# A change to a kernel

A Trainium2 kernel in raw Bass for eight cores. Each change is traced through the code before it is run; then its result is given, and at the end why.

## The inputs

From the reference program:

~~~python
kernel_name = 'mk_dlrm_tower_d1_rec_r8_d5b4e5'
~~~

The reference program's inputs, by name, type and shape, before any split over the cores:

~~~text
dense_ctx: float32 [2048, 16]
ids: int32 [2048, 32]
tbl_0: float32 [1000, 32]
tbl_1: float32 [1000, 32]
tbl_2: float32 [1000, 32]
tbl_3: float32 [125000, 32]
tbl_4: float32 [1000, 32]
tbl_5: float32 [125000, 32]
tbl_6: float32 [1000, 32]
tbl_7: float32 [12500, 32]
tbl_8: float32 [1000, 32]
tbl_9: float32 [125000, 32]
tbl_10: float32 [12500, 32]
tbl_11: float32 [12500, 32]
tbl_12: float32 [125000, 32]
tbl_13: float32 [1000, 32]
tbl_14: float32 [12500, 32]
tbl_15: float32 [125000, 32]
tbl_16: float32 [125000, 32]
tbl_17: float32 [12500, 32]
tbl_18: float32 [1250, 32]
tbl_19: float32 [125000, 32]
tbl_20: float32 [1250, 32]
tbl_21: float32 [12500, 32]
tbl_22: float32 [12500, 32]
tbl_23: float32 [1000, 32]
tbl_24: float32 [1250, 32]
tbl_25: float32 [1250, 32]
tbl_26: float32 [1000, 32]
tbl_27: float32 [1250, 32]
tbl_28: float32 [1000, 32]
tbl_29: float32 [1000, 32]
tbl_30: float32 [1250, 32]
tbl_31: float32 [1000, 32]
W_top1: float32 [145, 512]
b_top1: float32 [512]
W_top2: float32 [512, 256]
b_top2: float32 [256]
W_top3: float32 [256, 1]
L0_rec_W0: float32 [128, 1024]
L0_rec_b0: float32 [128]
L0_rec_W1: float32 [128, 2048]
L0_rec_b1: float32 [128]
L0_rec_W2: float32 [1, 2048]
L0_rec_b2: float32 [1]
~~~

## The kernel

This version passes the check below. Parts that the changes do not touch are left out, as marked.

~~~python
import numpy as np
import concourse.bass as bass
from concourse import mybir
from contextlib import ExitStack
F32 = mybir.dt.float32
F32R = mybir.dt.float32r
I32 = mybir.dt.int32
ALU = mybir.AluOpType
ACT = mybir.ActivationFunctionType
AX = mybir.AxisListType
CORES = 8
B, F, D = 2048 // CORES, 32, 32
O = 128
H = O // 2
DENSE, HID1, HID2 = 16, 512, 256
T = 512
SB = T // D
NQ = B // SB
QUAD = 4
NK = NQ // QUAD
REP = 128 // F
ROT_PAIRS = F // REP // 2
GATHERS = SB * F // 128
SHIFT_S, SHIFT_HALF = 4, F // 2
SHIFT0 = [t % 4 + SHIFT_HALF * (t // 4) for t in range(2 * ROT_PAIRS)]
ROT = 2 * ROT_PAIRS
W0_TILES, W1_TILES, W2_TILES = 4, 16, QUAD
W1_SPLIT = W1_TILES // 2 + 2
AHEAD = 2
STREAM = [("L1", 0, 0), ("L1", 0, 1), ("L1", 1, 0), ("L1", 1, 1), ("L0", 0, 0), ("L1", 2, 0), ("L1", 2, 1), ("L0", 1, 0),
          ("L1", 3, 0), ("L1", 3, 1)]
def forms_of(entry):
    kind, u, half = entry
    return "split" if kind == "L1" and half == 1 and u >= 1 else "whole"
P_RING, PART_RING = 8, 4
X_RING, XG_RING, XQ_RING, XREP_RING, DIRECT_RING = 3, 4, 3, 2, 3
LOW_BACK = 2
AT_Z0, AT_Z1 = 3, 6
AT_H1LO, AT_DIRECT = 7, 7
AT_V = 7
AT_X_MAIN = 9
Z2_PRODUCT, Z2_SUM, Z2_OUT = (1, 3), (1, 5), (1, 6)
WARM_UP = 10
TOP_LOAD_STEP = 2
XS_AT = {0: [3], 1: [6], 3: [8], 4: [9], 5: [10, 11], 6: [12], 7: [13], 8: [14], 9: [15]}
XS_LATE = {0: [4, 5], 1: [7]}
XQ_AT = {1: [0, 1, 2, 3, 4, 5], 2: [6, 7], 4: [8], 5: [9], 6: [10, 11], 7: [12], 8: [13], 9: [14], 10: [15]}
def gather_after(q, g):
    if q < QUAD:
        return None if q < 3 else 1 + g // 2
    n = (q - QUAD) * GATHERS + g
    return 2 + 7 * n // 8 if q < 2 * QUAD else 20 + 2 * (n - QUAD * GATHERS)
TO_HID1, TO_HID2, TO_Y = [(13, 9), (14, 1), (14, 2), (14, 3)], (15, 3), (15, 5)
HID1_OUT, HID2_OUT, Y_OUT = {(14, 3): (0, 1), (14, 7): (2, 3)}, (15, 6), (15, 7)
MLP_BLOCKS = [(0, 3 * QUAD * SB), (3 * QUAD * SB, B)]
LAST_B = MLP_BLOCKS[-1][1] - MLP_BLOCKS[-1][0]
class Slot:
    def __init__(self, entry, step, at):
        (self.kind, self.u, self.half), maker = entry
        self.split = maker == "split"
        self.step, self.at = step, at
        self.q = step + AHEAD if self.kind == "L0" else step
def all_slots():
    layer0, layer1 = ([k for k in STREAM if k[0] == kind] for kind in ("L0", "L1"))
    slots = [Slot((e, forms_of(e)), step, i) for step in range(-AHEAD, 0) for i, e in enumerate(layer0)]
    for q in range(NQ):
        stream = STREAM if q + AHEAD < NQ else layer1
        slots += [Slot((e, forms_of(e)), q, at) for at, e in enumerate(stream)]
    part = 0
    for n, x in enumerate(slots):
        x.n = n + 1
        part += x.split
        x.part = part
    return slots
SLOTS = all_slots()
STEPS = {q: [x for x in SLOTS if x.step == q] for q in range(-AHEAD, NQ)}
PARTS = [x for x in SLOTS if x.split]
FIRST_L1 = next(x.n for x in SLOTS if x.kind == "L1")
def slot_of(kind, q, u, half=0):
    return next(x for x in SLOTS if (x.kind, x.q, x.u, x.half) == (kind, q, u, half))
def last_of(kind, q):
    return [x for x in SLOTS if (x.kind, x.q) == (kind, q)][-1]
def windows(xs, q, first, rows):
    return bass.AP(tensor=xs.tensor, offset=xs.offset + (2 * F * q + first) * T,
                   ap=[[T, F], [SHIFT_S * T, REP], [1, rows * T]])
def scratch_rows(xs, q, n):
    return bass.AP(tensor=xs.tensor, offset=xs.offset + 2 * F * q * T + GATHERS * D * n,
                   ap=[[T, F], [F * T, 2], [1, GATHERS * D]])
def px_unit(q):
    return q if q < QUAD else QUAD - 1 + q // QUAD
def last_chunk(unit):
    return unit if unit < QUAD else QUAD * (unit - QUAD + 2) - 1
PX_AT = {(0, 6): 2, (1, 6): 3, **{(QUAD * k - AHEAD, 8): QUAD - 1 + k for k in range(1, NK)}}
def build(nc, table, ids, dense_ctx, w0_d, w0x_d, w1_d, w2_d, bias_d, ones_d,
          W_top1, b_top1, W_top2, b_top2, W_top3, out):
    ctx = ExitStack()
    with ctx:
        def sb(name, shape, dt=F32):
            return ctx.enter_context(nc.sbuf_tensor(name, shape, dt))
        def ps(name, shape):
            return ctx.enter_context(nc.psum_tensor(name, shape, F32))
        def sem(name):
            return ctx.enter_context(nc.semaphore(name))
        xs = nc.dram_tensor("x_scratch", (NQ, 2 * F, T), F32).ap()
        ids_t = sb("ids_t", [128, NQ * GATHERS + 1], I32)
        idx, base = ids_t[:, 0:NQ * GATHERS], ids_t[:, NQ * GATHERS:NQ * GATHERS + 1]
        XG = sb("XG", [128, XG_RING, GATHERS * D])
        XQ, XQrot = sb("XQ", [128, XQ_RING, T]), sb("XQrot", [128, T])
        xrep = sb("xrep", [128, XREP_RING, T])
        xrot = sb("xrot", [128, X_RING, ROT, T])
        hT_rows = sb("hT_rows", [128, T])
        hT = hT_rows[0:H, :]
        hrep = sb("hrep", [128, 2, 2, T])
        P = sb("P", [128, P_RING, 2, T])
        Phi, Plo = sb("Phi", [128, PART_RING, 2, T], F32R), sb("Plo", [128, PART_RING, 2, T], F32R)
        PX = sb("PX", [128, T])
# ... lines 117 to 121 left out
        ones = sb("ones", [128, QUAD])
        z2m = sb("z2m", [128, NK, QUAD, SB // REP, REP])
        feat = sb("feat", [128, B])
        w0x = sb("w0x", [128, 2, 4, 128])
        w0x_sum, w0x_low = sb("w0x_sum", [128, 4, 128]), sb("w0x_low", [128, 2, 128])
        W0xhi, W0xmix = sb("W0xhi", [128, 4, 128], F32R), sb("W0xmix", [128, 2, 128], F32R)
        W0f, W1f = sb("W0f", [128, W0_TILES, 128]), sb("W1f", [128, W1_TILES, 128])
# ... lines 129 to 131 left out
        bias = sb("bias", [128, 3])
# ... lines 133 to 139 left out
        ones_row, y_last = sb("ones_row", [1, LAST_B]), sb("y_last", [LAST_B, 1])
        bt2_row, wt3_row = (w0x[0:n, r, 0:2, :].rearrange("p q n -> p (q n)") for r, n in ((0, 1), (1, LAST_B)))
        y, hid2_last = xrep[0:1, 0, 0:MLP_BLOCKS[0][1]], xrep[0:LAST_B, 1, 0:HID2]
        w0a, w0b = (hid1[:, 2 * n:2 * n + 2, :].rearrange("p k n -> p (k n)").rearrange("p (t n) -> p t n", n=128)
                    for n in range(2))
        w2 = hid2[:, :, :].rearrange("p k n -> p (k n)").rearrange("p (t n) -> p t n", n=128)
        pz0, pz1, pV = ps("pz0", [128, 2, T]), ps("pz1", [128, 2, T]), ps("pV", [128, 2, T])
        pM = ps("pM", [128, 2, T])
        idx_loaded, idx_ready = sem("idx_loaded"), sem("idx_ready")
        w0_loaded, w0x_loaded, w2_loaded, bias_loaded = (sem("w0_loaded"), sem("w0x_loaded"), sem("w2_loaded"),
                                                         sem("bias_loaded"))
        top_loaded, w1f_loaded = sem("top_loaded"), sem("w1f_loaded")
        w2f_loaded = sem("w2f_loaded")
        w0_sum, w_hi, w_low_rows, w_lo, z2m_zero = (sem("w0_sum"), sem("w_hi"), sem("w_low_rows"), sem("w_lo"),
                                                    sem("z2m_zero"))
        xg_gathered = [sem(f"xg_gathered{r}") for r in range(XG_RING)]
        xs_written = [sem(f"xs_written{r}") for r in range(XG_RING)]
        xq_loaded = [sem(f"xq_loaded{r}") for r in range(XQ_RING)]
        xqrot_loaded = sem("xqrot_loaded")
        xrep_loaded = [sem(f"xrep_loaded{r}") for r in range(XREP_RING)]
        early_loaded = [sem(f"early_loaded{r}") for r in range(X_RING)]
        across_loaded = [sem(f"across_loaded{q}") for q in range(AHEAD)]
        late_loaded = [sem(f"late_loaded{r}") for r in range(X_RING)]
        h_made = sem("h_made")
        h_loaded = [sem(f"h_loaded{r}") for r in range(2)]
        made = sem("made")
        hi_ready, lo_ready, main_done = sem("hi_ready"), sem("lo_ready"), sem("main_done")
        px_made, pxhi_ready, pxlo_ready = sem("px_made"), sem("pxhi_ready"), sem("pxlo_ready")
# ... lines 168 to 175 left out
        TOP_LOADS = 10
        def gathered(q):
            return xg_gathered[q % XG_RING], 16 * GATHERS * (q // XG_RING + 1)
        def written(q):
            return xs_written[q % XG_RING], 16 * REP * (q // XG_RING + 1)
        def write_scratch(engine, q, parts):
            engine.wait_ge(*gathered(q))
            for n in parts:
                engine.dma_start(scratch_rows(xs, q, n), XG[F * n:F * n + F, q % XG_RING, :].unsqueeze(1)
                                 .broadcast_to([F, 2, GATHERS * D])).then_inc(xs_written[q % XG_RING], 16)
        def turn(q, ring):
            return 16 * (q // ring + 1)
        def hid1_psum(blk, m):
            first, end = MLP_BLOCKS[blk]
            n = end - first
            if blk == 0:
                return pM[:, m // 2, n * (m % 2):n * (m % 2) + n]
            return pM[:, m, 0:n] if m < 2 else pz0[:, m % 2, 0:n]
        block = ctx.enter_context(nc.Block())
        @block.sync
        def _(sp):
            def load_xrep(q):
                if q >= XREP_RING:
                    sp.wait_ge(made, last_of("L0", q - XREP_RING).n)
                    if q - XREP_RING < QUAD:
                        sp.wait_ge(px_made, q - XREP_RING + 1)
                sp.wait_ge(*written(q))
                sp.dma_start(xrep[:, q % XREP_RING, :], xs[q, 0:F, :].unsqueeze(1).broadcast_to([F, REP, T])
                             ).then_inc(xrep_loaded[q % XREP_RING], 16)
            def load_early(q):
                if q >= X_RING:
                    sp.wait_ge(made, slot_of("L1", q - X_RING, 1, 1).n)
                sp.wait_ge(*written(q))
                sp.dma_start(xrot[:, q % X_RING, 0:ROT // 2, :].rearrange("p r t -> p (r t)"),
                             windows(xs, q, SHIFT0[0], ROT // 2)).then_inc(early_loaded[q % X_RING], 16)
            def load_across(q):
                sp.wait_ge(*written(q))
                sp.dma_start(xrot[:, q % X_RING, ROT // 2, :], windows(xs, q, SHIFT0[ROT // 2], 1)).then_inc(across_loaded[q], 16)
            def load_late(q):
                if q >= X_RING:
                    sp.wait_ge(made, last_of("L1", q - X_RING).n)
                    if q - X_RING < QUAD:
                        sp.wait_ge(px_made, q - X_RING + 1)
                sp.wait_ge(*written(q))
                first = ROT // 2 + (q < AHEAD)
                sp.dma_start(xrot[:, q % X_RING, first:ROT, :].rearrange("p r t -> p (r t)"),
                             windows(xs, q, SHIFT0[first], ROT - first)).then_inc(late_loaded[q % X_RING], 16)
            def load_xq(q):
                k, c = divmod(q, QUAD)
                rows = slice(F * c, F * c + F)
                if k >= XQ_RING:
                    sp.wait_ge(q_done, k - XQ_RING + 1)
                sp.wait_ge(*written(q))
                sp.dma_start(XQ[rows, k % XQ_RING, :], xs[q, 0:F, :]).then_inc(xq_loaded[k % XQ_RING], 16)
                if k >= 1:
                    if k >= 2:
                        sp.wait_ge(px_made, QUAD + k - 1)
                    sp.dma_start(XQrot[rows, :], xs[q, F // 2:F // 2 + F, :]).then_inc(xqrot_loaded, 16)
            def load_top(n):
                to, of = [(wt1[:, :], W_top1[0:128, :]),
                          (wtz[:, :], W_top1[128:129, :].broadcast_to([128, HID1])),
                          (wtd, W_top1[129:129 + DENSE, :]),
                          (denseT, dense_ctx),
                          (wt2[:, :, :], W_top2.rearrange("(k p) n -> p k n", p=128)),
                          (wt3[:, :, :], W_top3.rearrange("(k p) n -> p k n", p=128)),
                          (bt1[:, :], b_top1.rearrange("(m p) -> p m", p=128)),
                          (bt2[:, :], b_top2.rearrange("(m p) -> p m", p=128)),
                          (bt2_row, b_top2.rearrange("(o n) -> o n", o=1)),
                          (wt3_row, W_top3.rearrange("n o -> o n").broadcast_to([LAST_B, HID2]))][n]
                sp.dma_start(to, of, allow_slow_non_contiguous=True).then_inc(top_loaded, 16)
            sp.dma_start(ids_t[:, :], ids).then_inc(idx_loaded, 16)
            write_scratch(sp, 0, range(REP // 2))
            for q in range(AHEAD):
                load_xrep(q)
                load_early(q)
                load_across(q)
            load_late(0)
            write_scratch(sp, 2, range(REP))
            load_late(1)
            load_xrep(2)
            load_early(2)
            load_late(2)
            for q in range(NQ):
                for c in XS_AT.get(q, []):
                    write_scratch(sp, c, range(REP))
                for c in XQ_AT.get(q, []):
                    load_xq(c)
                if q + X_RING < NQ:
# ... lines 264 to 269 left out
                if 0 <= q - TOP_LOAD_STEP < TOP_LOADS:
                    load_top(q - TOP_LOAD_STEP)
            sp.wait_ge(y_copied, 1)
            sp.dma_start(out[0:MLP_BLOCKS[0][1], :].rearrange("n o -> o n"), y).then_inc(stored, 16)
            sp.wait_ge(y_ready, 1)
            sp.dma_start(out[MLP_BLOCKS[1][0]:B, :], y_last[:, :]).then_inc(stored, 16)
            sp.wait_ge(stored, 16 * len(MLP_BLOCKS))
        @block.gpsimd
        def _(pool):
            def gather(q, g):
                if q >= XG_RING and g == 0:
                    pool.wait_ge(*written(q - XG_RING))
                after = gather_after(q, g)
                if after is not None:
                    pool.wait_ge(made, after)
                n = q * GATHERS + g
                nc.gpsimd.indirect_dma_start(XG[:, q % XG_RING, D * g:D * g + D], None, table,
                                             bass.IndirectOffsetOnAxis(ap=idx[:, n:n + 1], axis=0)
                                             ).then_inc(xg_gathered[q % XG_RING], 16)
            pool.wait_ge(idx_ready, 1)
            for q in range(NQ):
                for g in range(GATHERS):
                    gather(q, g)
        @block.vector
        def _(dve):
            def product(x):
                ring = x.n - 1
                if ring >= P_RING:
                    before = SLOTS[ring - P_RING]
                    if before.split:
                        dve.wait_ge(lo_ready, before.part)
                    else:
                        dve.wait_ge(main_done, before.n)
                pair = xrot[:, x.q % X_RING, 2 * x.u:2 * x.u + 2, :]
                if 2 * x.u < ROT // 2:
                    dve.wait_ge(early_loaded[x.q % X_RING], turn(x.q, X_RING))
                else:
                    dve.wait_ge(late_loaded[x.q % X_RING], turn(x.q, X_RING))
                    if x.q < AHEAD:
                        dve.wait_ge(across_loaded[x.q], 16)
                if x.kind == "L1":
                    dve.wait_ge(h_loaded[x.q % 2], 32 * (x.q // 2 + 1))
                    other = hrep[:, x.q % 2, x.half, :]
                else:
                    dve.wait_ge(xrep_loaded[x.q % XREP_RING], turn(x.q, XREP_RING))
                    other = xrep[:, x.q % XREP_RING, :]
                nc.vector.tensor_tensor(P[:, ring % P_RING, :, :], pair,
                                        other.unsqueeze(1).broadcast_to([128, 2, T]), ALU.mult).then_inc(made, 1)
            def low_part(x):
                if not x.split:
                    return
                dve.wait_ge(hi_ready, x.part)
                whole = P[:, (x.n - 1) % P_RING, :, :]
                r = (x.part - 1) % PART_RING
                nc.vector.tensor_tensor(Plo[:, r, :, :], whole, Phi[:, r, :, :].bitcast(F32),
                                        ALU.subtract).then_inc(lo_ready, 1)
            def px_product(unit):
                if unit >= 1:
                    dve.wait_ge(pxlo_ready, unit)
                if unit < QUAD:
                    if unit < AHEAD:
                        dve.wait_ge(across_loaded[unit], 16)
                    else:
                        dve.wait_ge(late_loaded[unit % X_RING], turn(unit, X_RING))
                    dve.wait_ge(xrep_loaded[unit % XREP_RING], turn(unit, XREP_RING))
                    one, other = xrep[:, unit % XREP_RING, :], xrot[:, unit % X_RING, ROT // 2, :]
                else:
                    k = unit - QUAD + 1
                    dve.wait_ge(xqrot_loaded, 16 * QUAD * k)
                    dve.wait_ge(xq_loaded[k % XQ_RING], QUAD * turn(k, XQ_RING))
                    one, other = XQ[:, k % XQ_RING, :], XQrot[:, :]
                nc.vector.tensor_tensor(PX[:, :], one, other, ALU.mult).then_inc(px_made, 1)
            def px_low(unit):
                dve.wait_ge(pxhi_ready, unit + 1)
                nc.vector.tensor_tensor(PXlo[:, unit % 2, :], PX[:, :], PXhi[:, unit % 2, :].bitcast(F32),
                                        ALU.subtract).then_inc(pxlo_ready, 1)
            def h1_low(q):
                dve.wait_ge(h1_ready, q + 1)
                nc.vector.tensor_tensor(h1[H:128, :], h1f, h1[0:H, :].bitcast(F32),
                                        ALU.subtract).then_inc(h1lo_ready, 1)
            def direct_sum(q):
                dve.wait_ge(z0_read, q + 1)
                dve.wait_ge(z1_read, q + 1)
                nc.vector.tensor_reduce(feat[:, SB * q:SB * q + SB],
                                        direct[:, q % DIRECT_RING, :].rearrange("p (b d) -> p b d", d=D),
                                        AX.X, ALU.add).then_inc(direct_used, 1)
            def z2_product(k):
                if k >= 1:
                    dve.wait_ge(z2_sum, k)
                dve.wait_ge(v_done, QUAD * (k + 1))
                dve.wait_ge(xq_loaded[k % XQ_RING], QUAD * turn(k, XQ_RING))
                nc.vector.tensor_tensor(Qp[:, :], pV[:, k % 2, :], XQ[:, k % XQ_RING, :], ALU.mult).then_inc(q_done, 1)
            dve.wait_ge(idx_loaded, 16)
            nc.vector.tensor_tensor(idx, idx, base.broadcast_to([128, NQ * GATHERS]), ALU.add).then_inc(idx_ready, 1)
            dve.wait_ge(w0_loaded, 16)
            nc.vector.tensor_tensor(W0f[:, :, :], w0a, w0b, ALU.add).then_inc(w0_sum, 1)
            dve.wait_ge(w0x_loaded, 16)
            nc.vector.tensor_tensor(w0x_sum[:, :, :], w0x[:, 0, :, :], w0x[:, 1, :, :], ALU.add).then_inc(w0_sum, 1)
            nc.vector.memset(ones_row[:, :], 1.0)
            nc.vector.memset(z2m[:, :, :, :, :], 0.0).then_inc(z2m_zero, 1)
            dve.wait_ge(w_hi, 1)
            nc.vector.tensor_tensor(w0x_low[:, :, :], w0x_sum[:, 0:2, :], W0xhi[:, 0:2, :].bitcast(F32),
                                    ALU.subtract).then_inc(w_low_rows, 1)
            dve.wait_ge(w_low_rows, 1)
            nc.vector.tensor_tensor(W0xmix[:, :, :], w0x_low[:, :, :], W0xhi[:, 2:4, :].bitcast(F32),
                                    ALU.add).then_inc(w_lo, 1)
            for step in range(-AHEAD, 0):
                for x in STEPS[step]:
                    product(x)
                px_product(step + AHEAD)
                px_low(step + AHEAD)
            dve.wait_ge(w_hi, 2)
            dve.wait_ge(w1f_loaded, 16)
            nc.vector.tensor_tensor(W1lo[:, :, :], W1f[:, W1_SPLIT:W1_TILES, :], W1hi[:, :, :].bitcast(F32),
                                    ALU.subtract).then_inc(w_lo, 1)
            dve.wait_ge(w_hi, 3)
            dve.wait_ge(w2_loaded, 16)
            nc.vector.tensor_tensor(W2lo[:, :, :], w2, W2hi[:, :, :].bitcast(F32), ALU.subtract).then_inc(w_lo, 1)
            order = [x for q in range(NQ) for x in STEPS[q]]
            behind = [None] * LOW_BACK + order
# ... lines 390 to 416 left out
        def _(act):
            def high_part(x):
                if not x.split:
                    return
                if x.part > PART_RING:
                    act.wait_ge(main_done, PARTS[x.part - 1 - PART_RING].n)
                act.wait_ge(made, x.n)
                whole = P[:, (x.n - 1) % P_RING, :, :]
                nc.scalar.copy(Phi[:, (x.part - 1) % PART_RING, :, :], whole).then_inc(hi_ready, 1)
            def px_high(unit):
                act.wait_ge(px_made, unit + 1)
                if unit >= 2:
                    act.wait_ge(z0_done, last_chunk(unit - 2) + 1)
                nc.scalar.copy(PXhi[:, unit % 2, :], PX[:, :]).then_inc(pxhi_ready, 1)
            def z0_out(q):
                act.wait_ge(z0_done, q + 1)
                if q >= 1:
                    act.wait_ge(h_loaded[(q - 1) % 2], 32 * ((q + 1) // 2))
                nc.scalar.activation(hT, pz0[0:H, q % 2, :], ACT.Relu,
                                     bias=b0t[0:H, :]).then_inc(h_made, 1)
                if q >= DIRECT_RING:
                    act.wait_ge(direct_used, q - DIRECT_RING + 1)
                nc.scalar.activation(direct[0:H, q % DIRECT_RING, :], pz0[H:128, q % 2, :], ACT.Relu,
                                     bias=b0t[H:128, :]).then_inc(z0_read, 1)
            def spread_h(q):
                act.wait_ge(h_made, q + 1)
                if q >= 2:
                    act.wait_ge(made, last_of("L1", q - 2).n)
                for half in range(2):
                    act.dma_start(hrep[:, q % 2, half, :], hT[F * half:F * half + F, :].unsqueeze(1)
                                  .broadcast_to([F, REP, T])).then_inc(h_loaded[q % 2], 16)
            def z1_out(q):
                act.wait_ge(main_done, last_of("L1", q).n)
                z = pz1[:, q % 2, :]
                if q >= 1:
                    act.wait_ge(v_done, q)
                if q + 1 < NQ:
                    nc.scalar.activation(h1[0:H, :], z[0:H, :], ACT.Relu, bias=b1t[0:H, :])
                nc.scalar.activation(h1f, z[0:H, :], ACT.Relu, bias=b1t[0:H, :]).then_inc(h1_ready, 1)
                nc.scalar.activation(direct[H:128, q % DIRECT_RING, :], z[H:128, :], ACT.Relu,
                                     bias=b1t[H:128, :]).then_inc(z1_read, 1)
            def z2_out(k):
                act.wait_ge(z2_sum, k + 1)
                if k == 0:
                    act.wait_ge(z2m_zero, 1)
                for b in range(REP):
                    rows = slice(D * b, D * b + D)
                    sums = pV[rows, k % 2, 0:SB // REP * QUAD].rearrange("p (n c) -> p c n", c=QUAD)
                    nc.scalar.activation(z2m[rows, k, :, :, b], sums, ACT.Relu, bias=b2t[rows, :]).then_inc(z2_ready, 1)
            act.dma_start(hid1[:, :, :].rearrange("p k n -> p (k n)"), w0_d).then_inc(w0_loaded, 16)
            act.dma_start(w0x[:, :, :, :].rearrange("p k t n -> p (k t n)"), w0x_d).then_inc(w0x_loaded, 16)
            act.dma_start(bias[:, :], bias_d).then_inc(bias_loaded, 16)
            act.dma_start(W1f[:, :, :], w1_d).then_inc(w1f_loaded, 16)
            act.dma_start(w2, w2_d).then_inc(w2_loaded, 16)
            act.dma_start(W2f[:, :], w2_d[0:H, W2_TILES - 1, :]).then_inc(w2f_loaded, 16)
            act.dma_start(ones[:, :], ones_d).then_inc(ones_loaded, 16)
            act.wait_ge(w0_sum, 2)
            nc.scalar.copy(W0xhi[:, :, :], w0x_sum[:, :, :]).then_inc(w_hi, 1)
            write_scratch(act, 0, range(REP // 2, REP))
            write_scratch(act, 1, range(REP))
            act.wait_ge(w1f_loaded, 16)
            nc.scalar.copy(W1hi[:, :, :], W1f[:, W1_SPLIT:W1_TILES, :]).then_inc(w_hi, 1)
            act.wait_ge(w2_loaded, 16)
            nc.scalar.copy(W2hi[:, :, :], w2).then_inc(w_hi, 1)
            act.wait_ge(bias_loaded, 16)
            for q in range(AHEAD):
                px_high(q)
                z0_out(q)
                spread_h(q)
            def hid1_out(blk, parts=range(HID1 // 128)):
                first, end = MLP_BLOCKS[blk]
                for m in parts:
                    act.wait_ge(hid1_done, 4 * blk + (2 * (m // 2) + 2 if blk == 0 else m + 1))
                    nc.scalar.activation(hid1[:, m, first:end], hid1_psum(blk, m), ACT.Relu,
                                         bias=bt1[:, m:m + 1]).then_inc(hid1_act, 1)
            def hid2_out():
                first, end = MLP_BLOCKS[0]
                for m in range(HID2 // 128):
                    act.wait_ge(hid2_done, m + 1)
                    nc.scalar.activation(hid2[:, m, first:end], pM[:, m, 0:end - first], ACT.Relu,
                                         bias=bt2[:, m:m + 1]).then_inc(hid2_act, 1)
            def y_out():
                act.wait_ge(y_done, 1)
                nc.scalar.copy(y, pM[0:1, 0, 0:MLP_BLOCKS[0][1]]).then_inc(y_copied, 1)
            for q in range(NQ):
                for x in STEPS[q]:
                    high_part(x)
                    if (q, x.at) in PX_AT:
                        px_high(PX_AT[q, x.at])
                    if 1 <= q < NQ - 1 and x.at == AT_Z0:
                        z0_out(q + 1)
                        spread_h(q + 1)
                    if q >= 1 and x.at == AT_Z1:
                        z1_out(q - 1)
                    if q >= QUAD and (q % QUAD, x.at) == Z2_OUT:
                        z2_out(q // QUAD - 1)
# ... lines 513 to 523 left out
        def _(pe):
            def main(x):
                if x.kind == "L0":
                    acc, full_w = pz0[:, x.q % 2, :], W0f[:, 2 * x.u:2 * x.u + 2, :]
                    opens, closes = x.u == 0, False
                    if opens and x.q >= 2:
                        pe.wait_ge(z0_read, x.q - 1)
                else:
                    first = W1_TILES // 2 * x.half + 2 * x.u
                    acc, full_w = pz1[:, x.q % 2, :], W1f[:, first:first + 2, :]
                    split = slice(first - W1_SPLIT, first - W1_SPLIT + 2)
                    opens, closes = (x.u, x.half) == (0, 0), x is last_of("L1", x.q)
                    if opens and x.q >= 2:
                        pe.wait_ge(z1_read, x.q - 1)
                    if x.n == FIRST_L1:
                        pe.wait_ge(w1f_loaded, 16)
                if x.split:
                    r = (x.part - 1) % PART_RING
                    if x.part == 1:
                        pe.wait_ge(w_lo, 2)
                    hi_w, lo_w = W1hi[:, split, :], W1lo[:, split, :]
                    pe.wait_ge(hi_ready, x.part)
                    for t in range(2):
                        nc.tensor.matmul(acc, lo_w[:, t, :], Phi[:, r, t, :], start=opens and t == 0, stop=False)
                        nc.tensor.matmul(acc, hi_w[:, t, :], Phi[:, r, t, :], start=False, stop=False)
                    pe.wait_ge(lo_ready, x.part)
                    for t in range(2):
                        last = nc.tensor.matmul(acc, hi_w[:, t, :], Plo[:, r, t, :], start=False,
                                                stop=closes and t == 1)
                else:
                    pe.wait_ge(made, x.n)
                    for t in range(2):
                        last = nc.tensor.matmul(acc, full_w[:, t, :], P[:, (x.n - 1) % P_RING, t, :],
                                                start=opens and t == 0, stop=closes and t == 1)
                last.then_inc(main_done, 1)
            def x_main(q):
                pe.wait_ge(pxlo_ready, px_unit(q) + 1)
                acc, r = pz0[:, q % 2, :], px_unit(q) % 2
                rows, n = (slice(0, 128), 0) if q < QUAD else (slice(F * (q % QUAD), F * (q % QUAD) + F), 1)
                nc.tensor.matmul(acc, W0xmix[rows, n, :], PXhi[rows, r, :], start=False, stop=False)
                nc.tensor.matmul(acc, W0xhi[rows, n, :], PXlo[rows, r, :], start=False, stop=True).then_inc(z0_done, 1)
# ... lines 565 to 577 left out
            def layer2_sum(k):
                if k == 0:
                    pe.wait_ge(ones_loaded, 16)
                pe.wait_ge(q_done, k + 1)
                for n in range(SB // REP):
                    last = nc.tensor.matmul(pV[:, k % 2, QUAD * n:QUAD * n + QUAD], Qp[:, 128 * n:128 * n + 128],
                                            ones[:, :], start=True, stop=True)
                last.then_inc(z2_sum, 1)
# ... lines 586 to 589 left out
                def dense(m):
                    nc.tensor.matmul(hid1_psum(blk, m), wtd[:, 128 * m:128 * m + 128], denseT[:, first:end],
                                     start=True, stop=False)
                def features(m):
                    nc.tensor.matmul(hid1_psum(blk, m), wt1[:, 128 * m:128 * m + 128], feat[:, first:end],
                                     start=False, stop=False)
                def layer2_sums(m):
                    nc.tensor.matmul(hid1_psum(blk, m), wtz[:, 128 * m:128 * m + 128], z2,
                                     start=False, stop=True).then_inc(hid1_done, 1)
# ... lines 599 to 622 left out
            def to_hid2():
                first, end = MLP_BLOCKS[0]
                for k in range(HID1 // 128):
                    pe.wait_ge(hid1_act, 4)
                    for m in range(HID2 // 128):
                        last = nc.tensor.matmul(pM[:, m, 0:end - first], wt2[:, k, 128 * m:128 * m + 128],
                                                hid1[:, k, first:end], start=k == 0, stop=k == 3)
                        if k == 3:
                            last.then_inc(hid2_done, 1)
            def to_y():
                first, end = MLP_BLOCKS[0]
                pe.wait_ge(hid2_act, 2)
                for k in range(HID2 // 128):
                    last = nc.tensor.matmul(pM[0:1, 0, 0:end - first], wt3[:, k, :], hid2[:, k, first:end],
                                            start=k == 0, stop=k == 1)
                last.then_inc(y_done, 1)
            def last_to_hid2():
                first, end = MLP_BLOCKS[1]
                sums = pz1[0:end - first, 0, 0:HID2]
                for k in range(HID1 // 128):
                    pe.wait_ge(hid1_act, 4 + k + 1)
                    last = nc.tensor.matmul(sums, hid1[:, k, first:end], wt2[:, k, :], start=False, stop=k == 3)
                last.then_inc(hid2_done, 1)
            pe.wait_ge(w0_sum, 1)
            for n in range(WARM_UP):
                nc.tensor.matmul(pz1[:, 0, :], W0f[:, 0, :], W0f[:, :, :].rearrange("p t n -> p (t n)"),
                                 start=True, stop=True)
            for step in range(-AHEAD, 0):
                for x in STEPS[step]:
                    main(x)
                if step == -AHEAD:
                    pe.wait_ge(w_lo, 1)
                x_main(step + AHEAD)
            for q in range(NQ):
                for x in STEPS[q]:
                    main(x)
                    if q + AHEAD < NQ and x.at == AT_X_MAIN:
                        x_main(q + AHEAD)
                    if q >= 1 and x.at == AT_V:
                        if q == 1:
                            pe.wait_ge(w_lo, 3)
                        layer2(q - 1)
                    if q >= QUAD and (q % QUAD, x.at) == Z2_SUM:
                        layer2_sum(q // QUAD - 1)
# ... lines 667 to 674 left out
def rotations():
    i, s = np.divmod(np.arange(128), REP)
    return (i[:, None] + np.array(SHIFT0)[None, :] + SHIFT_S * s[:, None]) % F
def laid_out(inputs):
# ... lines 679 to 687 left out
    w0x = np.zeros((2, 4, 128, O), W0.dtype)
    for term, rows in enumerate((pair[:F // 2], pair[F // 2:])):
        for half in range(2):
            w0x[term, 2 * half, 128 // 2 * half:128 // 2 * (half + 1):REP] = rows
            for c in range(QUAD):
                w0x[term, 2 * half + 1, F * c + F // 2 * half:F * c + F // 2 * (half + 1)] = rows
    w1 = np.concatenate([W1[:, i + F * half, m].transpose(1, 2, 0) for half in range(2)], axis=1)
    w2 = np.zeros((128, W2_TILES, 128), W2.dtype)
    for c in range(QUAD):
        w2[:, c, F * c:F * c + F] = np.concatenate([W2, W2])
    tables = [np.asarray(inputs[f"tbl_{n}"]) for n in range(F)]
    first_row = np.cumsum([0] + [t.shape[0] for t in tables[:-1]])
    shared = {"table": np.concatenate(tables), "w1": w1, "w2": w2,
              "w0": np.concatenate([w0a, w0b], axis=1).reshape(128, -1), "w0x": w0x.transpose(2, 0, 1, 3).reshape(128, -1),
              "ones": np.kron(np.eye(QUAD, dtype=np.float32), np.ones((F, 1), np.float32)),
              "bias": np.stack([np.broadcast_to(np.asarray(inputs["L0_rec_b" + n]), 128) for n in "012"], axis=1)}
    for name in ("W_top1", "b_top1", "W_top2", "b_top2", "W_top3"):
        shared[name] = np.asarray(inputs[name])
    shared = {name: np.ascontiguousarray(a) for name, a in shared.items()}
    ids = np.asarray(inputs["ids"]).reshape(CORES, B, F)
    ids = ids.reshape(CORES, NQ, REP, GATHERS, F).transpose(0, 2, 4, 1, 3).reshape(CORES, 128, -1)
    base = np.broadcast_to(np.tile(first_row, REP).astype(ids.dtype)[:, None], (CORES, 128, 1))
    ids = np.concatenate([ids, base], axis=2)
    dense = np.asarray(inputs["dense_ctx"]).reshape(CORES, B, DENSE).transpose(0, 2, 1)
    own = [{"ids": np.ascontiguousarray(ids[c]), "dense": np.ascontiguousarray(dense[c])} for c in range(CORES)]
    return shared, own
def kernel(**inputs):
    import concourse.bacc as bacc
    from concourse.bass_utils import run_bass_kernel_spmd
    shared, own = laid_out(inputs)
    nc = bacc.Bacc("TRN2", target_bir_lowering=False, num_devices=CORES)
    d = {name: nc.dram_tensor("in_" + name, a.shape, mybir.dt.from_np(a.dtype), kind="ExternalInput").ap()
         for name, a in {**shared, **own[0]}.items()}
    out = nc.dram_tensor("y_out", (B, 1), F32, kind="ExternalOutput").ap()
    build(nc, d["table"], d["ids"], d["dense"], d["w0"], d["w0x"], d["w1"], d["w2"], d["bias"], d["ones"],
          d["W_top1"], d["b_top1"], d["W_top2"], d["b_top2"], d["W_top3"], out)
    maps = [{"in_" + name: a for name, a in {**shared, **mine}.items()} for mine in own]
    r = run_bass_kernel_spmd(nc, maps, core_ids=list(range(CORES)))
    return np.concatenate([core["y_out"] for core in r.results])
~~~

## The check

Each version is built for the chip and then run in the instruction-level simulator with its race detector on. The run must end, and the outputs must be finite and agree with the reference within bounds. A version can fail by a data race, a semaphore race, a deadlock, NaN or inf, wrong values, a read of memory that it has not written, or a refusal by the build. The simulator fills memory that was never written with NaN and refuses most reads of bytes that still belong to an earlier tile. The race detector takes semaphore waits and drains, with what follows from them, as order. Queue order serves between TensorE's matmuls and transposes, except in the row-tile case below; on another engine it does not order a compute instruction's write after an earlier compute instruction's read, whatever the distance. It also counts as data races, when nothing orders them, two engines on one PSUM bank and 32-partition quadrant, reads included; two matmuls from different row tiles of one tiling mode into one bank and quadrant; and two Pool instructions in which different Q7 cores both read or both write the same 16 partitions, the cores being counted from each operand's start partition. A wait on an engine's compute instruction covers its earlier compute instructions. Most reads of SBUF or PSUM bytes last written under another tensor's name are refused, padding included.

## Change 1, to the kernel above

~~~diff
--- before.py
+++ after.py
@@ -27,10 +27,13 @@
 W0_TILES, W1_TILES, W2_TILES = 4, 16, QUAD
 W1_SPLIT = W1_TILES // 2 + 2
 AHEAD = 2
-STREAM = [("L1", 0, 0), ("L1", 0, 1), ("L1", 1, 0), ("L1", 1, 1), ("L0", 0, 0), ("L1", 2, 0), ("L1", 2, 1), ("L0", 1, 0),
-          ("L1", 3, 0), ("L1", 3, 1)]
+PICKS = 2 + ROT // 2
+LAYER1 = [("L1", u, half, 0) for u in range(ROT_PAIRS) for half in range(2)]
+STREAM = LAYER1[0:4] + [("L0", 0, 0, 2)] + LAYER1[4:6] + [("L0", 1, 0, 2)] + LAYER1[6:8]
+FIRST_STREAM = (LAYER1[0:4] + [("L0", 0, 0, 1), ("L0", 1, 0, 1)] + LAYER1[4:6] + [("L0", 0, 0, 2)] + LAYER1[6:8]
+                + [("L0", 1, 0, 2)])
 def forms_of(entry):
-    kind, u, half = entry
+    kind, u, half, _ = entry
     return "split" if kind == "L1" and half == 1 and u >= 1 else "whole"
 P_RING, PART_RING = 8, 4
 X_RING, XG_RING, XQ_RING, XREP_RING, DIRECT_RING = 3, 4, 3, 2, 3
@@ -38,7 +41,8 @@
 AT_Z0, AT_Z1 = 3, 6
 AT_H1LO, AT_DIRECT = 7, 7
 AT_V = 7
-AT_X_MAIN = 9
+AT_X_MAIN = {**{(q, 9): q + AHEAD for q in range(1, NQ - AHEAD)}, (0, 6): 1, (0, 11): 2}
+AT_FIRST_Z0 = 7
 Z2_PRODUCT, Z2_SUM, Z2_OUT = (1, 3), (1, 5), (1, 6)
 WARM_UP = 10
 TOP_LOAD_STEP = 2
@@ -56,16 +60,15 @@
 LAST_B = MLP_BLOCKS[-1][1] - MLP_BLOCKS[-1][0]
 class Slot:
     def __init__(self, entry, step, at):
-        (self.kind, self.u, self.half), maker = entry
-        self.split = maker == "split"
+        self.kind, self.u, self.half, ahead = entry
+        self.split = forms_of(entry) == "split"
         self.step, self.at = step, at
-        self.q = step + AHEAD if self.kind == "L0" else step
+        self.q = step + ahead
 def all_slots():
-    layer0, layer1 = ([k for k in STREAM if k[0] == kind] for kind in ("L0", "L1"))
-    slots = [Slot((e, forms_of(e)), step, i) for step in range(-AHEAD, 0) for i, e in enumerate(layer0)]
+    slots = [Slot(e, -1, u) for u, e in enumerate([("L0", 0, 0, 1), ("L0", 1, 0, 1)])]
     for q in range(NQ):
-        stream = STREAM if q + AHEAD < NQ else layer1
-        slots += [Slot((e, forms_of(e)), q, at) for at, e in enumerate(stream)]
+        stream = FIRST_STREAM if q == 0 else STREAM if q + AHEAD < NQ else LAYER1
+        slots += [Slot(e, q, at) for at, e in enumerate(stream)]
     part = 0
     for n, x in enumerate(slots):
         x.n = n + 1
@@ -73,7 +76,7 @@
         x.part = part
     return slots
 SLOTS = all_slots()
-STEPS = {q: [x for x in SLOTS if x.step == q] for q in range(-AHEAD, NQ)}
+STEPS = {q: [x for x in SLOTS if x.step == q] for q in range(-1, NQ)}
 PARTS = [x for x in SLOTS if x.split]
 FIRST_L1 = next(x.n for x in SLOTS if x.kind == "L1")
 def slot_of(kind, q, u, half=0):
@@ -90,8 +93,8 @@
     return q if q < QUAD else QUAD - 1 + q // QUAD
 def last_chunk(unit):
     return unit if unit < QUAD else QUAD * (unit - QUAD + 2) - 1
-PX_AT = {(0, 6): 2, (1, 6): 3, **{(QUAD * k - AHEAD, 8): QUAD - 1 + k for k in range(1, NK)}}
-def build(nc, table, ids, dense_ctx, w0_d, w0x_d, w1_d, w2_d, bias_d, ones_d,
+PX_AT = {(0, 5): 1, (0, 10): 2, (1, 6): 3, **{(QUAD * k - AHEAD, 8): QUAD - 1 + k for k in range(1, NK)}}
+def build(nc, table, ids, dense_ctx, w0_d, w0x_d, w1_d, w2_d, bias_d, ones_d, pick_d,
           W_top1, b_top1, W_top2, b_top2, W_top3, out):
     ctx = ExitStack()
     with ctx:
@@ -143,13 +146,22 @@
         w0a, w0b = (hid1[:, 2 * n:2 * n + 2, :].rearrange("p k n -> p (k n)").rearrange("p (t n) -> p t n", n=128)
                     for n in range(2))
         w2 = hid2[:, :, :].rearrange("p k n -> p (k n)").rearrange("p (t n) -> p t n", n=128)
-        pz0, pz1, pV = ps("pz0", [128, 2, T]), ps("pz1", [128, 2, T]), ps("pV", [128, 2, T])
-        pM = ps("pM", [128, 2, T])
+        pick = P[:, P_RING - 1, :, :].rearrange("p t n -> p (t n)").rearrange("p (k n) -> p k n", n=128)
+        first_banks, last_banks = ps("first_banks", [128, 4, T]), ps("last_banks", [128, 4, T])
+        pz1, pV = first_banks[:, 0:2, :], first_banks[:, 2:4, :]
+        pz0, pM = last_banks[:, 0:2, :], last_banks[:, 2:4, :]
+        def picked(k):
+            banks, k = (first_banks, k) if k < QUAD else (last_banks, k - QUAD)
+            return banks[:, :, GATHERS * D * k:GATHERS * D * k + GATHERS * D]
+        def by_blocks(a):
+            return a.rearrange("p (n c) -> p n c", n=REP)
         idx_loaded, idx_ready = sem("idx_loaded"), sem("idx_ready")
         w0_loaded, w0x_loaded, w2_loaded, bias_loaded = (sem("w0_loaded"), sem("w0x_loaded"), sem("w2_loaded"),
                                                          sem("bias_loaded"))
         top_loaded, w1f_loaded = sem("top_loaded"), sem("w1f_loaded")
-        w2f_loaded = sem("w2f_loaded")
+        w2f_loaded, pick_loaded = sem("w2f_loaded"), sem("pick_loaded")
+        pick_done, copied_a, copied_v, h_spread = (sem("pick_done"), sem("copied_a"), sem("copied_v"),
+                                                   sem("h_spread"))
         w0_sum, w_hi, w_low_rows, w_lo, z2m_zero = (sem("w0_sum"), sem("w_hi"), sem("w_low_rows"), sem("w_lo"),
                                                     sem("z2m_zero"))
         xg_gathered = [sem(f"xg_gathered{r}") for r in range(XG_RING)]
@@ -158,7 +170,7 @@
         xqrot_loaded = sem("xqrot_loaded")
         xrep_loaded = [sem(f"xrep_loaded{r}") for r in range(XREP_RING)]
         early_loaded = [sem(f"early_loaded{r}") for r in range(X_RING)]
-        across_loaded = [sem(f"across_loaded{q}") for q in range(AHEAD)]
+        across_loaded = {q: sem(f"across_loaded{q}") for q in (1, 2)}
         late_loaded = [sem(f"late_loaded{r}") for r in range(X_RING)]
         h_made = sem("h_made")
         h_loaded = [sem(f"h_loaded{r}") for r in range(2)]
@@ -185,6 +197,8 @@
                                  .broadcast_to([F, 2, GATHERS * D])).then_inc(xs_written[q % XG_RING], 16)
         def turn(q, ring):
             return 16 * (q // ring + 1)
+        def turn_past_first(q, ring):
+            return 16 * ((q + ring - 1) // ring)
         def hid1_psum(blk, m):
             first, end = MLP_BLOCKS[blk]
             n = end - first
@@ -217,7 +231,7 @@
                     if q - X_RING < QUAD:
                         sp.wait_ge(px_made, q - X_RING + 1)
                 sp.wait_ge(*written(q))
-                first = ROT // 2 + (q < AHEAD)
+                first = ROT // 2 + (q < X_RING)
                 sp.dma_start(xrot[:, q % X_RING, first:ROT, :].rearrange("p r t -> p (r t)"),
                              windows(xs, q, SHIFT0[first], ROT - first)).then_inc(late_loaded[q % X_RING], 16)
             def load_xq(q):
@@ -244,16 +258,18 @@
                           (wt3_row, W_top3.rearrange("n o -> o n").broadcast_to([LAST_B, HID2]))][n]
                 sp.dma_start(to, of, allow_slow_non_contiguous=True).then_inc(top_loaded, 16)
             sp.dma_start(ids_t[:, :], ids).then_inc(idx_loaded, 16)
-            write_scratch(sp, 0, range(REP // 2))
-            for q in range(AHEAD):
-                load_xrep(q)
-                load_early(q)
-                load_across(q)
+            sp.dma_start(P[:, P_RING - 1, :, :].rearrange("p t n -> p (t n)"), pick_d).then_inc(pick_loaded, 16)
+            write_scratch(sp, 0, range(REP))
             load_late(0)
+            write_scratch(sp, 1, range(REP))
+            load_xrep(1)
+            load_early(1)
+            load_across(1)
             write_scratch(sp, 2, range(REP))
             load_late(1)
             load_xrep(2)
             load_early(2)
+            load_across(2)
             load_late(2)
             for q in range(NQ):
                 for c in XS_AT.get(q, []):
@@ -277,6 +293,8 @@
         @block.gpsimd
         def _(pool):
             def gather(q, g):
+                if q == XG_RING and g == 0:
+                    pool.wait_ge(pick_done, PICKS)
                 if q >= XG_RING and g == 0:
                     pool.wait_ge(*written(q - XG_RING))
                 after = gather_after(q, g)
@@ -301,17 +319,26 @@
                     else:
                         dve.wait_ge(main_done, before.n)
                 pair = xrot[:, x.q % X_RING, 2 * x.u:2 * x.u + 2, :]
-                if 2 * x.u < ROT // 2:
-                    dve.wait_ge(early_loaded[x.q % X_RING], turn(x.q, X_RING))
+                if 2 * x.u >= ROT // 2:
+                    dve.wait_ge(late_loaded[x.q % X_RING], turn(x.q, X_RING))
+                    if x.q in across_loaded:
+                        dve.wait_ge(across_loaded[x.q], 16)
+                elif x.q == 0:
+                    dve.wait_ge(copied_a, 3 + x.u)
+                    dve.wait_ge(copied_v, 2)
                 else:
-                    dve.wait_ge(late_loaded[x.q % X_RING], turn(x.q, X_RING))
-                    if x.q < AHEAD:
-                        dve.wait_ge(across_loaded[x.q], 16)
-                if x.kind == "L1":
-                    dve.wait_ge(h_loaded[x.q % 2], 32 * (x.q // 2 + 1))
+                    dve.wait_ge(early_loaded[x.q % X_RING], turn_past_first(x.q, X_RING))
+                if x.kind == "L1" and x.q == 0:
+                    dve.wait_ge(h_spread, x.half + 1)
+                    other = pV[:, x.half, :]
+                elif x.kind == "L1":
+                    dve.wait_ge(h_loaded[x.q % 2], 2 * turn_past_first(x.q, 2))
                     other = hrep[:, x.q % 2, x.half, :]
                 else:
-                    dve.wait_ge(xrep_loaded[x.q % XREP_RING], turn(x.q, XREP_RING))
+                    if x.q == 0:
+                        dve.wait_ge(copied_a, 1)
+                    else:
+                        dve.wait_ge(xrep_loaded[x.q % XREP_RING], turn_past_first(x.q, XREP_RING))
                     other = xrep[:, x.q % XREP_RING, :]
                 nc.vector.tensor_tensor(P[:, ring % P_RING, :, :], pair,
                                         other.unsqueeze(1).broadcast_to([128, 2, T]), ALU.mult).then_inc(made, 1)
@@ -327,12 +354,17 @@
                 if unit >= 1:
                     dve.wait_ge(pxlo_ready, unit)
                 if unit < QUAD:
-                    if unit < AHEAD:
-                        dve.wait_ge(across_loaded[unit], 16)
+                    if unit == 0:
+                        dve.wait_ge(copied_a, 1)
+                        dve.wait_ge(copied_v, 2)
                     else:
-                        dve.wait_ge(late_loaded[unit % X_RING], turn(unit, X_RING))
-                    dve.wait_ge(xrep_loaded[unit % XREP_RING], turn(unit, XREP_RING))
-                    one, other = xrep[:, unit % XREP_RING, :], xrot[:, unit % X_RING, ROT // 2, :]
+                        if unit in across_loaded:
+                            dve.wait_ge(across_loaded[unit], 16)
+                        else:
+                            dve.wait_ge(late_loaded[unit % X_RING], turn(unit, X_RING))
+                        dve.wait_ge(xrep_loaded[unit % XREP_RING], turn_past_first(unit, XREP_RING))
+                    one = xrep[:, unit % XREP_RING, :]
+                    other = xrot[:, unit % X_RING, ROT // 2, :]
                 else:
                     k = unit - QUAD + 1
                     dve.wait_ge(xqrot_loaded, 16 * QUAD * k)
@@ -373,11 +405,13 @@
             dve.wait_ge(w_low_rows, 1)
             nc.vector.tensor_tensor(W0xmix[:, :, :], w0x_low[:, :, :], W0xhi[:, 2:4, :].bitcast(F32),
                                     ALU.add).then_inc(w_lo, 1)
-            for step in range(-AHEAD, 0):
-                for x in STEPS[step]:
-                    product(x)
-                px_product(step + AHEAD)
-                px_low(step + AHEAD)
+            for k in range(QUAD, PICKS):
+                dve.wait_ge(pick_done, k + 1)
+                nc.vector.tensor_copy(by_blocks(xrot[:, 0, k - 1, :]), picked(k)).then_inc(copied_v, 1)
+            for x in STEPS[-1]:
+                product(x)
+            px_product(0)
+            px_low(0)
             dve.wait_ge(w_hi, 2)
             dve.wait_ge(w1f_loaded, 16)
             nc.vector.tensor_tensor(W1lo[:, :, :], W1f[:, W1_SPLIT:W1_TILES, :], W1hi[:, :, :].bitcast(F32),
@@ -430,8 +464,10 @@
                 nc.scalar.copy(PXhi[:, unit % 2, :], PX[:, :]).then_inc(pxhi_ready, 1)
             def z0_out(q):
                 act.wait_ge(z0_done, q + 1)
-                if q >= 1:
-                    act.wait_ge(h_loaded[(q - 1) % 2], 32 * ((q + 1) // 2))
+                if q == 1:
+                    act.wait_ge(h_spread, 2)
+                elif q >= 2:
+                    act.wait_ge(h_loaded[(q - 1) % 2], 2 * turn_past_first(q - 1, 2))
                 nc.scalar.activation(hT, pz0[0:H, q % 2, :], ACT.Relu,
                                      bias=b0t[0:H, :]).then_inc(h_made, 1)
                 if q >= DIRECT_RING:
@@ -472,17 +508,17 @@
             act.dma_start(ones[:, :], ones_d).then_inc(ones_loaded, 16)
             act.wait_ge(w0_sum, 2)
             nc.scalar.copy(W0xhi[:, :, :], w0x_sum[:, :, :]).then_inc(w_hi, 1)
-            write_scratch(act, 0, range(REP // 2, REP))
-            write_scratch(act, 1, range(REP))
+            for k in range(QUAD):
+                act.wait_ge(pick_done, QUAD)
+                to = xrep[:, 0, :] if k == 0 else xrot[:, 0, k - 1, :]
+                nc.scalar.copy(by_blocks(to), picked(k)).then_inc(copied_a, 1)
             act.wait_ge(w1f_loaded, 16)
             nc.scalar.copy(W1hi[:, :, :], W1f[:, W1_SPLIT:W1_TILES, :]).then_inc(w_hi, 1)
+            px_high(0)
+            act.wait_ge(bias_loaded, 16)
+            z0_out(0)
             act.wait_ge(w2_loaded, 16)
             nc.scalar.copy(W2hi[:, :, :], w2).then_inc(w_hi, 1)
-            act.wait_ge(bias_loaded, 16)
-            for q in range(AHEAD):
-                px_high(q)
-                z0_out(q)
-                spread_h(q)
             def hid1_out(blk, parts=range(HID1 // 128)):
                 first, end = MLP_BLOCKS[blk]
                 for m in parts:
@@ -503,7 +539,7 @@
                     high_part(x)
                     if (q, x.at) in PX_AT:
                         px_high(PX_AT[q, x.at])
-                    if 1 <= q < NQ - 1 and x.at == AT_Z0:
+                    if q < NQ - 1 and x.at == (AT_Z0 if q else AT_FIRST_Z0):
                         z0_out(q + 1)
                         spread_h(q + 1)
                     if q >= 1 and x.at == AT_Z1:
@@ -645,19 +681,28 @@
                 last.then_inc(hid2_done, 1)
             pe.wait_ge(w0_sum, 1)
             for n in range(WARM_UP):
-                nc.tensor.matmul(pz1[:, 0, :], W0f[:, 0, :], W0f[:, :, :].rearrange("p t n -> p (t n)"),
+                nc.tensor.matmul(pz0[:, 1, :], W0f[:, 0, :], W0f[:, :, :].rearrange("p t n -> p (t n)"),
                                  start=True, stop=True)
-            for step in range(-AHEAD, 0):
-                for x in STEPS[step]:
-                    main(x)
-                if step == -AHEAD:
-                    pe.wait_ge(w_lo, 1)
-                x_main(step + AHEAD)
+            pe.wait_ge(pick_loaded, 16)
+            pe.wait_ge(*gathered(0))
+            for k in range(PICKS):
+                for n in range(REP):
+                    rows = slice(F * n, F * n + F)
+                    last = nc.tensor.matmul(picked(k)[:, n, :], pick[rows, k, :], XG[rows, 0, :], start=True, stop=True)
+                last.then_inc(pick_done, 1)
+            pe.wait_ge(copied_v, 2)
+            for x in STEPS[-1]:
+                main(x)
+            pe.wait_ge(w_lo, 1)
+            x_main(0)
+            pe.wait_ge(h_made, 1)
+            for half in range(2):
+                nc.tensor.matmul(pV[:, half, :], pick[0:H, PICKS + half, :], hT, start=True, stop=True).then_inc(h_spread, 1)
             for q in range(NQ):
                 for x in STEPS[q]:
                     main(x)
-                    if q + AHEAD < NQ and x.at == AT_X_MAIN:
-                        x_main(q + AHEAD)
+                    if (q, x.at) in AT_X_MAIN:
+                        x_main(AT_X_MAIN[q, x.at])
                     if q >= 1 and x.at == AT_V:
                         if q == 1:
                             pe.wait_ge(w_lo, 3)
@@ -692,6 +737,13 @@
             for c in range(QUAD):
                 w0x[term, 2 * half + 1, F * c + F // 2 * half:F * c + F // 2 * (half + 1)] = rows
     w1 = np.concatenate([W1[:, i + F * half, m].transpose(1, 2, 0) for half in range(2)], axis=1)
+    pick = np.zeros((128, PICKS + 2, 128), np.float32)
+    for k in range(PICKS):
+        of = np.arange(128) // REP if k == 0 else m[:, k - 1]
+        for n in range(REP):
+            pick[F * n + of, k, np.arange(128)] = 1
+    for half in range(2):
+        pick[F * half + np.arange(128) // REP, PICKS + half, np.arange(128)] = 1
     w2 = np.zeros((128, W2_TILES, 128), W2.dtype)
     for c in range(QUAD):
         w2[:, c, F * c:F * c + F] = np.concatenate([W2, W2])
@@ -699,7 +751,7 @@
     first_row = np.cumsum([0] + [t.shape[0] for t in tables[:-1]])
     shared = {"table": np.concatenate(tables), "w1": w1, "w2": w2,
               "w0": np.concatenate([w0a, w0b], axis=1).reshape(128, -1), "w0x": w0x.transpose(2, 0, 1, 3).reshape(128, -1),
-              "ones": np.kron(np.eye(QUAD, dtype=np.float32), np.ones((F, 1), np.float32)),
+              "pick": pick.reshape(128, -1), "ones": np.kron(np.eye(QUAD, dtype=np.float32), np.ones((F, 1), np.float32)),
               "bias": np.stack([np.broadcast_to(np.asarray(inputs["L0_rec_b" + n]), 128) for n in "012"], axis=1)}
     for name in ("W_top1", "b_top1", "W_top2", "b_top2", "W_top3"):
         shared[name] = np.asarray(inputs[name])
@@ -719,7 +771,7 @@
     d = {name: nc.dram_tensor("in_" + name, a.shape, mybir.dt.from_np(a.dtype), kind="ExternalInput").ap()
          for name, a in {**shared, **own[0]}.items()}
     out = nc.dram_tensor("y_out", (B, 1), F32, kind="ExternalOutput").ap()
-    build(nc, d["table"], d["ids"], d["dense"], d["w0"], d["w0x"], d["w1"], d["w2"], d["bias"], d["ones"],
+    build(nc, d["table"], d["ids"], d["dense"], d["w0"], d["w0x"], d["w1"], d["w2"], d["bias"], d["ones"], d["pick"],
           d["W_top1"], d["b_top1"], d["W_top2"], d["b_top2"], d["W_top3"], out)
     maps = [{"in_" + name: a for name, a in {**shared, **mine}.items()} for mine in own]
     r = run_bass_kernel_spmd(nc, maps, core_ids=list(range(CORES)))
~~~

### Trace

1. Hunks in order.
- Constants: `PICKS = 2 + ROT // 2` = 6. `FIRST_STREAM` gives step 0 twelve slots. `Slot` takes its lead from the entry, step -2 goes, and `AT_X_MAIN` becomes a dict. `PX_AT` gains (0,5) and (0,10).
- PSUM: `first_banks` and `last_banks`, four banks each. `pz1`, `pV`, `pz0` and `pM` become views, with new views `picked(k)` and `pick` (in P slot 7).
- Semaphores: `pick_loaded`, `pick_done`, `copied_a`, `copied_v`, `h_spread`. `across_loaded` covers chunks 1 and 2.
- `turn_past_first` replaces `turn` where chunk 0 no longer loads.
- sync: the pick load, all of chunk 0's and 1's scratch writes, and no xrep, early or across load for chunk 0.
- gpsimd: `gather(4, 0)` waits on `pick_done`.
- vector: new waits in `product` and `px_product`, and two PSUM copies into `xrot[:, 0, 3:5]`.
- scalar: four PSUM copies into `xrep[:, 0]` and `xrot[:, 0, 0:3]`; `z0_out(0)` moves ahead of `W2hi`.
- tensor: warm-up goes to `pz0[:, 1]`; 24 pick matmuls; two spread matmuls into `pV`.
- host: the `pick` array and its argument.

2. Numbers. SB = 16, GATHERS = 4, REP = 4, ROT = 8, so `GATHERS * D` = 128. `pick` is 8 x 128 = 1024 columns, exactly P slot 7 (2 x 512). `picked(0..3)` covers columns 0:128 to 384:512 of each bank of `first_banks`. `picked(4)` and `picked(5)` are columns 0:128 and 128:256 of each bank of `last_banks`. PSUM holds 4 + 4 = 8 banks, all of it.

3. Do the pick matmuls put two row tiles in one bank? `rows = slice(F * n, F * n + F)` gives row tile n, and the output `picked(k)[:, n, :]` lies in bank n of its group. Each row tile keeps its own bank for every k. Operands `pick[rows]` and `XG[rows]` both start at 32n. The warm-up spans all 128 rows, so it is another tiling mode. No collision among TensorE writes here.

4. Do the ACT copies meet PE on a bank? Every copy has `act.wait_ge(pick_done, QUAD)`, so for k = 0 the wait is already for 4. The increment for k = 3 sits on the last matmul into `first_banks`, and PE then writes `last_banks`. The next writes to `first_banks` are the spread matmuls after `pe.wait_ge(h_made, 1)`. That increment comes from an ACT instruction behind the four copies, and a wait covers earlier ones. This side is closed, and its wait is for the whole group of banks, not per k.

5. Do the DVE copies meet PE on a bank? The lines are `for k in range(QUAD, PICKS): dve.wait_ge(pick_done, k + 1)` and a `tensor_copy` from `picked(k)`. First trip k = 4 waits for 5. The value 5 comes from the fourth matmul of k = 4. The copy then reads columns 0:128 of all four banks of `last_banks`, on 128 partitions.
PE goes straight on to k = 5: four matmuls into columns 128:256 of the same four banks and quadrants. In the PE loop no wait stands between `last.then_inc(pick_done, 1)` for k = 4 and the first matmul of k = 5. The only PE wait on the copies, `pe.wait_ge(copied_v, 2)`, comes after the loop. So the DVE read of k = 4 and the PE writes of k = 5 are unordered.
Disjoint columns do not help: the Trainium skill's PSUM page says that two engines on one bank and quadrant collide at different addresses too. Second trip k = 5 waits for 6, after the last pick, and PE then stops at `copied_v`; that one is clean.

6. Could anything else order step 5's pair? For the copy to follow k = 5, DVE would have to have seen `pick_done` 6 earlier. The DVE waits before it are `idx_loaded`, `w0_loaded`, `w0x_loaded`, `w_hi` 1 and `w_low_rows`, none of which derives from a pick. `w_hi` 1 is ACT's `W0xhi` copy, before ACT's own pick wait. For PE's k = 5 to follow the copy, PE would need a DVE signal, and its earlier waits are only `w0_sum`, `pick_loaded` and `gathered(0)`. Nothing orders the pair, on any schedule.

7. Chunk 0's `product` at step -1. u = 0 reads rotations 0 and 1 and waits `copied_a` 3, which covers xrep and those two. u = 1 waits 4 and `copied_v` 2, which covers rotations 2 and 3. `px_product(0)` reads rotation 4, written by k = 5. All written before read.

8. `turn_past_first`: for ring 3, q = 1, 2, 3 each give 16 and q = 4 gives 32; chunk 3 is ring slot 0's first early load, so 16 is right. For xrep's ring 2, q = 1 and 2 give 16 and q = 3 gives 32. `h_loaded` gives 32 for q = 1 and q = 2, two DMAs each. Counts agree.

9. Is `pick` overwritten early? P slot 7 is written by product n = 8, which is q 0, at 5, with no ring wait. DVE has by then waited `h_spread` 2 for the half-1 L1 product, after which PE no longer reads `pick`. `hT` is rewritten by `z0_out(1)` behind `h_spread` 2. The half-0 product reads bank `pV[:, 0]` while PE may write `pV[:, 1]`, a different bank. `pV` is the product's single PSUM input, which VectorE may take.

10. Deadlock? SP issues `pick` before any wait that depends on it; its `load_xrep(2)` waits `made` 2 and `px_made` 1, which need only picks and copies. ACT's `px_high(0)` needs `px_made` 1, for which DVE needs `copied_a` 4, issued earlier by ACT. PE's `x_main(0)` needs `pxlo_ready` 1 and `w_lo` 1, both reachable. `z0_out(0)` then yields `h_made`. No cycle in the printed start-up. The DVE main loop (lines 390 to 416) is left out, and its use of `PX_AT` cannot be traced.

11. XG slot 0 is reused by `gather(4, 0)`, guarded by `pick_done` 6 and `written(0)`. Closed.

12. Weighing: the fault of step 5 lies on the printed lines and holds on every schedule. DVE is released after the k = 4 picks while PE writes k = 5 into the same four banks. The check counts two engines on one bank and quadrant, reads included, as a data race. It comes in the start-up, ahead of any output. No other fault was found, so the forecast is a data race as a PSUM bank conflict.

Verdict before the run: it fails with a data race (chance of passing: 4 in 100).

### Result

The version failed with a data race.

~~~text
PsumBankConflict: PSUM bank conflict (core 0): DVE READ(last_banks) and the earlier PE WRITE(last_banks) both use PSUM bank 4, partitions 0-31, and nothing orders them: the earlier instruction is PE instruction #31 and engine DVE is only synchronized with PE instructions through #30.
Prior Instruction I-1989 :  PE Matmult out=[dt.float32@last_banks_set+128:[[2048, 128], [1, 128]]] in=[dt.float32@XG_set:[[512, 32], [1, 128]], dt.float32@P_set+7808:[[8192, 32], [1, 128]]] start_tensor_calc=True stop_tensor_calc=True tile_size=(32, 128) tile_position=(0, 0) 
Current Instruction I-624 : DVE TensorCopy wait:S[pick_done]>=5 out=[dt.float32@xrot_set+1536:[[12288, 128], [1, 512]]] in=[dt.float32@last_banks_set:[[2048, 128], [512, 4], [1, 128]]]  update:S[copied_v]++1
~~~

## Trying a fix

Step 5 found this: DVE's first copy waits `pick_done` 5, which reaches PE #30 (10 warm-ups plus 20 picks). PE #31 is the first k = 5 pick, in bank 4, columns 128:256. The copy must wait for all `PICKS`, as ACT's copies wait for all `QUAD`.

~~~diff
--- before.py
+++ after.py
@@ -407,5 +407,5 @@
                                     ALU.add).then_inc(w_lo, 1)
             for k in range(QUAD, PICKS):
-                dve.wait_ge(pick_done, k + 1)
+                dve.wait_ge(pick_done, PICKS)
                 nc.vector.tensor_copy(by_blocks(xrot[:, 0, k - 1, :]), picked(k)).then_inc(copied_v, 1)
             for x in STEPS[-1]:
~~~

Both copies now follow the last pick, and PE writes `last_banks` again only after `copied_v` 2, so both sides are ordered in all four banks. PE reaches `pick_done` 6 without DVE's copies, so no cycle arises. The ACT copies use the other banks. What remains is a fault that the first one hid, chiefly in the left-out DVE loop, where `px_product(1)` and `px_product(2)` now have to run. That is a small risk against a plain cure. Chance of passing: 88 in 100.

The patched version passed the check.

The run confirms that one wait closes the reported pair and that the check finds no second fault behind it; the patched version was not run on a chip. It cures the fault at its source. Given up is the overlap of the k = 4 copy with the k = 5 picks. The forecast's remark on the left-out DVE loop rests on unprinted lines. The Scalar engine's copies needed no mending.

## Why change 1 failed

The deciding rule comes from the check's text and the Trainium skill's PSUM page: two engines may not use one bank and quadrant at once, reads and disjoint columns included. Before the change there were no picks: chunk 0 reached `xrep` and `xrot` by DMA, so the start-up had no Vector read of PSUM. A chip is exposed too, since that page measured such overlaps as `PSUM_COLLISION`, status 1004, with wrong reads. Whether these two overlap in time on a chip was not run.

The trace in hindsight. Steps 5 and 6 decided it, and both hold: the first named the pair, and the second excluded any other order between them.

Step 10 named lines 390 to 416 as left out and limited its finding to the start-up. The patched version's pass settles its doubt about deadlock, and bears out the clean findings of steps 3, 4, 7, 8, 9 and 11, in the simulator only.

To carry over. When PSUM results are spread by columns across several banks and a second engine drains them piece by piece, check every matmul into the banks and quadrants that each read touches, not only those of the piece it reads. Each must be ordered before the read, by the reader's wait, or after it, by a wait of the Tensor engine that covers the drain.
